# A change to a kernel

A Trainium2 kernel in raw Bass. Each change is traced through the code before it is run; then its result is given, and at the end why.

## The inputs

From the reference program:

~~~python
kernel_name = 'mk_seq_preln_d1_jaxref_r4_9157f5'
~~~

The reference program's inputs, by name, type and shape:

~~~text
L0_attn_hidden_states: float32 [2, 1024, 512]
L0_attn_residual: float32 [2, 512, 512]
L0_attn_W_in: float32 [512, 2368]
L0_attn_conv_w: float32 [1280, 4]
L0_attn_conv_b: float32 [1280]
L0_attn_A_log: float32 [64]
L0_attn_D: float32 [64]
L0_attn_dt_bias: float32 [64]
L0_attn_norm_w: float32 [1024]
L0_attn_W_out: float32 [1024, 512]
L0_attn_mup_vector: float32 [2368]
L0_ffn_gate_w: float32 [1408, 512]
L0_ffn_up_w: float32 [1408, 512]
L0_ffn_down_w: float32 [512, 1408]
L0_ffn_gate_s: float32 [1408]
L0_ffn_up_s: float32 [1408]
L0_ffn_down_s: float32 [512]
~~~

## The kernel

This version passes the check below. Parts that the changes do not touch are left out, as marked.

~~~python
import concourse.bass as bass
from concourse import mybir
from contextlib import ExitStack
import numpy as np
F32 = mybir.dt.float32
F32R = mybir.dt.float32r
I32 = mybir.dt.int32
I16 = mybir.dt.int16
ACT = mybir.ActivationFunctionType
ALU = mybir.AluOpType
P = 128
BATCH, LEN, HID = 2, 1024, 512
# ... lines 13 to 19 left out
ZT = D_SSM // P
# ... lines 21 to 25 left out
GROUPS = 4
GH = HEADS // GROUPS
RING = GROUPS
LOWEST = -104.0
EVENTS = 10
PIECES = EVENTS + ZT // 2
# ... lines 32 to 52 left out
class Handover:
    def __init__(self, nc, ctx, x1_dram, gate_w, up_w, down_w, gate_c, up_c, down_c):
# ... lines 55 to 75 left out
        with ExitStack() as place:
            self.ring, self.state = sb(place, "ring", [P, RING, GH, Q]), sb(place, "state", [P, BATCH, D_SSM])
        self.h_hi = sb(ctx, "h_hi", [P, MT, BT], F32R)
        sb(ctx, "past_state", [P, RING * GH * Q + BATCH * D_SSM - MT * BT])
        with ExitStack() as place:
            self.xpad, self.sz = sb(place, "xpad", [P, HEADS, 2 * HEAD]), sb(place, "sz", [P, ZT, BATCH, P])
            self.rows, self.xw = sb(place, "rows", [P, D_SSM]), sb(place, "xw", [P, D_SSM])
# ... lines 83 to 119 left out
def mixer_phase(nc, x, w_in, w_out, packed, cum_dram, whole_dram, x1_dram, mlp_packed, down_s, hand, second):
    with ExitStack() as ctx:
# ... lines 122 to 126 left out
        ring, state, xpad, sz, rows, xw, cx = hand.ring, hand.state, hand.xpad, hand.sz, hand.rows, hand.xw, hand.cx
# ... lines 128 to 130 left out
        skip = sb("skip", [P, ZT, P])
        sq = sb("sq", [P, ZT, P])
        g_hi, g_lo = sb("g_hi", [P, ZT, P], F32R), sb("g_lo", [P, ZT, P], F32R)
        xin = sb("xin", [P, BATCH, HID])
        xres = hand.res
# ... lines 136 to 165 left out
        raw_in = [sem(f"raw_in{n}") for n in range(PIECES)]
        hi_made, lo_made = sem("hi_made"), sem("lo_made")
# ... lines 168 to 170 left out
        ring_in = [sem(f"ring_in{n}") for n in range(RING)]
# ... lines 172 to 188 left out
        update_made, state_faded, state_made = sem("update_made"), sem("state_faded"), sem("state_made")
        skip_made, y_made, gate_made, g_hi_made, g_split, squared, sq_folded = (
            sem("skip_made"), sem("y_made"), sem("gate_made"), sem("g_hi_made"), sem("g_split"), sem("squared"),
            sem("sq_folded"))
        ss_made, gvar_made, gvar_eps, rs_made, out_made, x1_made = (
            sem("ss_made"), sem("gvar_made"), sem("gvar_eps"), sem("rs_made"), sem("out_made"), hand.x1_made)
        x_by_block = x.rearrange("b (i p) h -> i p b h", p=P)
        x_by_step = x.rearrange("b (c t) h -> c b t h", t=Q)
        x1_by_step = x1_dram.rearrange("b (c t) h -> c b t h", t=Q)
        w_in_t = w_in.rearrange("(k p) n -> p k n", p=P)
        w_out_t = w_out.rearrange("(k p) n -> p k n", p=P)
        log_c = log1p_coefficients()
        def event_tiles(e):
            if e == 0:
                return [PT - 1]
            if e == 1:
                return [2 * ZT, 2 * ZT + 1]
            if e < 6:
                return [ZT + 2 * (e - 2), ZT + 2 * (e - 2) + 1]
            return [2 * (e - 6), 2 * (e - 6) + 1]
        def win(m):
            if m < ZT:
                return [w[:, :, m * P:(m + 1) * P] for w in hand.win_z]
            return [w[:, :, (m - ZT) * P:(m - ZT + 1) * P] for w in hand.win_x]
        def by_k(t, k):
            return t.rearrange("p (k n) -> p k n", k=k)
        landing = [ring[:, n, :, :].rearrange("p g t -> p (g t)") for n in range(RING)]
# ... lines 216 to 223 stand in the diff
                at = tiles[0] - (0 if tiles[0] < ZT else ZT)
                cols = slice(at * P, (at + len(tiles)) * P)
                hi, lo = hand.win_z if tiles[0] < ZT else hand.win_x
                return hi[:, :, cols], lo[:, :, cols], by_k(landing[n], KT)[:, :, 0:len(tiles) * P]
            k = slice(2 * (n - EVENTS), 2 * (n - EVENTS) + 2)
            return wout_hi[:, k, :], wout_lo[:, k, :], by_k(landing[n], 2)
        CONV_ORDER = [ZT, ZT + 1] + list(range(ZT))
        N_TAPS = CT * (TAPS - 1)
        def tap_at(m, k):
            n = CONV_ORDER.index(m)
            return 6 * (n // 2) + 2 * (k - 1) + n % 2
        flat = "p g t -> p (g t)"
        def col(at):
            return consts[:, at:at + 1]
        def half(b):
            return slice(b * Q, (b + 1) * Q)
        def cx_step(m, j):
            return cx[:, m, BATCH * j:BATCH * (j + 1), :].rearrange("p b t -> p (b t)")
        mlp = second(nc, ctx, hand, ps_g=[ps_out[:], ps_proj[0][:]], ps_u=[ps_x[:, BT:2 * BT], ps_proj[1][:]],
                     ps_t=[ps_tok[:], ps_x[:, 0:BT]], ps_o=[ps_y[:, 0:BT], ps_y[:, BT:2 * BT]])
        block = ctx.enter_context(nc.Block())
        @block.sync
        def _(sp):
            sp.dma_start(xin[:], x_by_block[0]).then_inc(x_in, 16)
            sp.dma_start(consts[:], packed).then_inc(consts_in, 16)
            for n in range(PIECES):
                raw = piece(n)[2]
# ... lines 251 to 254 left out
                elif n < EVENTS:
                    at = event_tiles(n)[0] * P
                    sp.dma_start(raw, w_in_t[:, :, at:at + 2 * P]).then_inc(raw_in[n], 16)
                else:
                    k = 2 * (n - EVENTS)
# ... lines 260 to 281 left out
            def load_res(i, j, first):
                if first:
                    sp.wait_ge(lo_made, PIECES)
                else:
                    sp.wait_ge(x1_out[j], 32 * i)
                for b in range(BATCH):
                    sp.dma_start(xres[half(b), j, :],
                                 x_by_step[bass.ds(STEPS * i + j, 1), b, :, :].rearrange("a t h -> (a t) h")).then_inc(xres_in[j], 16)
            def store_x1(i, j):
                sp.wait_ge(x1_made, STEPS * i + j + 1)
                for b in range(BATCH):
                    sp.dma_start(x1_by_step[STEPS * i + j, b, :, :], xres[half(b), j, :]).then_inc(x1_out[j], 16)
# ... lines 294 to 307 left out
            def load_low_rows(i):
                sp.wait_ge(carry_added, STEPS * i + 1)
                src, width = hand.low_part(3 * (i - 1) + 1)
                sp.dma_start(rows[:, 0:width], src).then_inc(hand.low_in_parts[1], 16)
# ... lines 312 to 321 left out
            def body(i, first, last):
# ... lines 323 to 359 left out
                if i == BLOCKS - 2:
                    sp.wait_ge(projected, EVENTS * i + EVENTS + 6)
# ... lines 362 to 367 left out
            sp.wait_ge(lo_made, LANDED_RING)
# ... lines 369 to 372 left out
            body(0, True, False)
            for i in range(1, BLOCKS - 1):
                body(i, False, False)
            body(BLOCKS - 1, False, True)
            sp.wait_ge(projected, EVENTS * BLOCKS)
# ... lines 378 to 398 left out
        def _(pool):
# ... lines 400 to 427 left out
            pool.wait_ge(lo_made, LANDED_PAD)
# ... lines 429 to 450 left out
            def fold_squares(c):
                pool.wait_ge(squared, c + 1)
                for f, n in enumerate(FOLDS):
                    if f > 0:
                        pool.wait_ge(sq_folded, len(FOLDS) * c + f)
                    pool.tensor_tensor(sq[:, 0:n, :], sq[:, 0:n, :], sq[:, n:2 * n, :], ALU.add).then_inc(sq_folded, 1)
# ... lines 457 to 468 left out
            def last_skip():
                pool.wait_ge(y_made, LAST)
                pool.tensor_tensor(skip[:].rearrange("p m (b t) -> p m b t", b=BATCH), cx[:, 0:ZT, BATCH:, :],
                                   consts[:, C_D:C_D + ZT].unsqueeze(2).unsqueeze(3).to_broadcast([P, ZT, BATCH, Q]),
                                   ALU.mult).then_inc(skip_made, 1)
            def body(i, first, last):
# ... lines 475 to 503 left out
            body(0, True, False)
            for i in range(1, BLOCKS - 1):
                body(i, False, False)
            body(BLOCKS - 1, False, True)
# ... lines 508 to 513 left out
        def _(act):
            act.wait_ge(consts_in, 16)
            act.activation(neg_a[:], col(C_ALOG), ACT.Exp).then_inc(a_made, 1)
            def weight_hi(n):
                act.wait_ge(raw_in[n], 32 if n == 0 else 16)
                hi, lo, raw = piece(n)
                if n < EVENTS:
                    act.activation(hi, raw, ACT.Copy).then_inc(hi_made, 1)
                    return
                for k in range(2):
                    made = act.activation(hi[:, k, :], raw[:, k, :], ACT.Copy, scale=col(C_NW + 2 * (n - EVENTS) + k))
                made.then_inc(hi_made, 1)
            def norm_hi(j, b):
                act.wait_ge(xn_turned, 2 * j + b + 1)
                act.activation(xn_hi[:, :, b * P:(b + 1) * P], ps_proj[b][:].rearrange("p (k t) -> p k t", k=KT),
                               ACT.Copy).then_inc(xn_hi_made, 1)
            def evacuate(j, e):
                act.wait_ge(projected, EVENTS * j + e + 1)
# ... lines 532 to 568 left out
            def first_taps(j, tiles):
                lo, hi = min(tiles), max(tiles) + 1
                act.wait_ge(evacuated, EVENTS * j + (2 if lo >= ZT else 3 + lo // 2))
# ... lines 572 to 579 left out
                act.wait_ge(halo_in, (CT // 2) * j + CONV_ORDER.index(lo) // 2 + 1)
# ... lines 581 to 583 left out
            def conv_silu(j, tiles):
                for m in tiles:
                    act.wait_ge(tap_made, N_TAPS * j + tap_at(m, TAPS - 1) + 1)
                    act.activation(cx[:, m, :, :], cx[:, m, :, :], ACT.Silu).then_inc(conv_made, 1)
            def keep_halo(j):
                act.wait_ge(tap_made, N_TAPS * (j + 1))
                act.activation(cin[:, :, 0:BATCH, 0:TAPS - 1], cin[:, :, BATCH:, Q:], ACT.Copy).then_inc(halo_kept, 1)
            def keep_tok(c):
                act.wait_ge(tok_turned, c + 1)
                act.activation(tok[:], ps_tok[:, 0:P], ACT.Copy).then_inc(tok_kept, 1)
            def keep_tokd(i, j):
                c = STEPS * i + j
                act.wait_ge(tokd_turned, c + 1)
                act.activation(tokd[:, j, :, :].rearrange("p n h -> p (n h)"), ps_tokd, ACT.Copy).then_inc(tokd_kept, 1)
            def clamp(c, g):
                act.wait_ge(diffed, GROUPS * c + g + 1)
                act.activation(ring[:, g, :, :], ring[:, g, :, :], ACT.Relu).then_inc(clamped, 1)
            def fade(c, g):
                act.wait_ge(clamped, GROUPS * c + g + 1)
                act.activation(ring[:, g, :, :], ring[:, g, :, :], ACT.Exp, scale=-1.0).then_inc(faded, 1)
            def make_skip(i, j):
                act.wait_ge(conv_made, CT * (i + 1))
                act.wait_ge(y_made, STEPS * i + j)
                for m in range(ZT):
                    made = act.activation(skip[:, m, :], cx_step(m, j), ACT.Copy, scale=col(C_D + m))
                made.then_inc(skip_made, 1)
            def gate_hi(c):
                act.wait_ge(gate_made, c + 1)
                if c < LAST:
                    act.wait_ge(out_made, c)
                act.activation(g_of(c)[0][:, :, :].rearrange("p m (b t) -> p m b t", b=BATCH), ps_y_by_tile, ACT.Copy).then_inc(g_hi_made, 1)
            def square(c):
                act.wait_ge(g_split, c + 1)
                act.wait_ge(ss_made, c)
                if c == 0:
                    act.wait_ge(lo_made, LANDED_SQ)
                act.activation(sq[:].rearrange("p m (b t) -> p m b t", b=BATCH), ps_y_by_tile, ACT.Square).then_inc(squared, 1)
            def mean_square(c, j):
                act.wait_ge(ss_made, c + 1)
                act.wait_ge(rs_made, c)
                act.activation(gvar[:, j:j + 1], ps_ss, ACT.Copy, scale=1.0 / D_SSM).then_inc(gvar_made, 1)
            def mlp_norm_hi(t):
# ... lines 626 to 640 stand in the diff
                fade(c, 1)
# ... lines 642 to 673 stand in the diff
                    square(c - 1)
                else:
                    square(c - 1)
                    evacuate(i + 1, 1)
                    clamp(c, 2)
# ... lines 679 to 684 stand in the diff
                if not last:
                    evacuate(i + 1, 3)
                    first_taps(i + 1, CONV_ORDER[0:2])
                if last:
                    mlp_norm_hi(0)
                    mlp_norm_hi(1)
                else:
                    make_skip(i, 1)
                    first_taps(i + 1, CONV_ORDER[2:4])
                    first_taps(i + 1, CONV_ORDER[4:6])
                    make_run(i + 1)
                    evacuate(i + 1, 4)
                    first_taps(i + 1, CONV_ORDER[6:8])
                    conv_silu(i + 1, CONV_ORDER[0:4])
                    evacuate(i + 1, 5)
                mean_square(c - 1, 0)
                if not last:
                    first_taps(i + 1, CONV_ORDER[8:10])
                    conv_silu(i + 1, CONV_ORDER[4:8])
                    conv_silu(i + 1, CONV_ORDER[8:10])
                    keep_halo(i + 1)
                    keep_tokd(i + 1, 0)
                gate_hi(c)
            weight_hi(0)
            weight_hi(1)
            norm_hi(0, 0)
            norm_hi(0, 1)
            for n in range(2, 6):
                weight_hi(n)
            act.wait_ge(zeroed, 7)
            evacuate(0, 0)
            evacuate(0, 1)
            first_taps(0, CONV_ORDER[0:2])
            evacuate(0, 2)
            first_taps(0, CONV_ORDER[2:4])
            weight_hi(6)
            make_run(0)
            evacuate(0, 3)
            first_taps(0, CONV_ORDER[4:6])
            weight_hi(7)
            evacuate(0, 4)
            first_taps(0, CONV_ORDER[6:8])
            evacuate(0, 5)
# ... lines 728 to 739 stand in the diff
            body(BLOCKS - 1, False, True)
            c = STEPS * BLOCKS - 1
            square(c)
            mlp_norm_hi(2)
            mlp_norm_hi(3)
            mean_square(c, 1)
            mlp.scalar(act)
        @block.vector
        def _(dve):
            def weight_lo(n):
                dve.wait_ge(hi_made, n + 1)
                hi, lo, raw = piece(n)
                if n < EVENTS:
                    dve.tensor_tensor(lo, raw, hi, ALU.subtract).then_inc(lo_made, 1)
                    return
                for k in range(2):
                    made = dve.scalar_tensor_tensor(lo[:, k, :], raw[:, k, :], col(C_NW + 2 * (n - EVENTS) + k),
                                                    hi[:, k, :], ALU.mult, ALU.subtract)
                made.then_inc(lo_made, 1)
            def norm_stats(j):
                dve.wait_ge(x_in, 16 * j + 16)
                for b in range(BATCH):
                    dve.bn_stats(stats[:, b, :], xin[:, b, :]).then_inc(stats_made, 1)
                dve.wait_ge(stats_made, 2 * j + 2)
                dve.sem_inc(stats_seen, 1)
                for b in range(BATCH):
                    dve.bn_aggr(moments[:, b, :], stats[:, b, :]).then_inc(moments_made, 1)
            def normalise(j):
                dve.wait_ge(rstd_made, j + 1)
                for b in range(BATCH):
                    dve.tensor_scalar(xin[:, b, :], xin[:, b, :], moments[:, b, 0:1], rstd[:, b:b + 1],
                                      ALU.subtract, ALU.mult).then_inc(xn_made, 1)
            def norm_lo(j, b):
                dve.wait_ge(xn_hi_made, 2 * j + b + 1)
                t = slice(b * P, (b + 1) * P)
                dve.tensor_tensor(xn_lo[:, :, t], ps_proj[b][:].rearrange("p (k t) -> p k t", k=KT), xn_hi[:, :, t],
                                  ALU.subtract).then_inc(xn_split, 1)
            def soft(j, n):
                dve.wait_ge(soft_step, LOGN * j + n)
                dve.scalar_tensor_tensor(dt_p[:], dt_p[:], log_c[LOGN - 1 - n], dt_e[:], ALU.add, ALU.mult).then_inc(soft_step, 1)
# ... lines 780 to 792 left out
            def conv_tap(j, tiles, k):
                for m in tiles:
                    if k == 1:
                        dve.wait_ge(tap_first, CT * j + CONV_ORDER.index(m) + 1)
# ... lines 797 to 803 left out
            def mask_cb(c):
                dve.wait_ge(cb_summed, c + 1)
                if c == 0:
                    dve.wait_ge(filled, 4)
                dve.tensor_tensor(ps_cb, ps_cb, causal[:], ALU.mult).then_inc(cb_made, 1)
# ... lines 809 to 821 left out
            def make_xpad(i, j):
                c = STEPS * i + j
                dve.wait_ge(x_turned, c + 1)
                dve.wait_ge(tokd_kept, c + 1)
                dve.wait_ge(ring_free, GROUPS * c)
                dve.wait_ge(xw_made, c)
                for odd in range(2):
                    dve.tensor_tensor(xpad_half(odd), by_head_half(ps_x[:], odd), pick(tokd[:, j, DT, :], odd),
                                      ALU.mult).then_inc(xpad_made, 1)
            def scale_carry(i, j):
                c = STEPS * i + j
                dve.wait_ge(carry_made, c)
                dve.wait_ge(carry_added, c - 1)
                dve.tensor_tensor(rows[:].rearrange(by_head, d=HEAD), ps_x[:].rearrange(by_head, d=HEAD), spread_heads(j, RUN),
                                  ALU.mult).then_inc(carry_scaled, 1)
            def mix(c, g):
                dve.wait_ge(faded, GROUPS * c + g + 1)
                dve.wait_ge(cb_made, c + 1)
                dve.tensor_tensor(ring[:, g, :, :], ring[:, g, :, :], ps_cb.unsqueeze(1).to_broadcast([P, GH, Q]),
                                  ALU.mult).then_inc(mixed, 1)
            def update_state(c, h):
                dve.wait_ge(update_made, 2 * c + h + 1)
                s, new = state[:, :, h * 512:(h + 1) * 512], ps_x[:].rearrange("p (b n) -> p b n", b=BATCH)
                if c == 0:
                    dve.tensor_copy(s, new).then_inc(state_made, 1)
                    return
                dve.wait_ge(state_faded, c)
                dve.tensor_tensor(s, s, new, ALU.add).then_inc(state_made, 1)
            def make_y(c):
                dve.wait_ge(ring_free, GROUPS * (c + 1))
                dve.wait_ge(skip_made, c + 1)
                dve.tensor_tensor(ps_y_by_tile, ps_y_by_tile, skip[:].rearrange("p m (b t) -> p m b t", b=BATCH),
                                  ALU.add).then_inc(y_made, 1)
            def gate(i, j):
                dve.wait_ge(y_made, STEPS * i + j + 1)
                dve.wait_ge(evacuated, EVENTS * i + EVENTS)
                dve.tensor_tensor(ps_y_by_tile, ps_y_by_tile, sz[:, :, :, half(j)], ALU.mult).then_inc(gate_made, 1)
            def gate_lo(c):
                dve.wait_ge(g_hi_made, c + 1)
                hi, lo = g_of(c)
                dve.tensor_tensor(lo[:, :, :].rearrange("p m (b t) -> p m b t", b=BATCH), ps_y_by_tile,
                                  hi[:, :, :].rearrange("p m (b t) -> p m b t", b=BATCH), ALU.subtract).then_inc(g_split, 1)
            def make_x1(c):
                i, j = divmod(c, STEPS)
                dve.wait_ge(out_made, c + 1)
                dve.wait_ge(rs_made, c + 1)
# ... lines 868 to 917 stand in the diff
                    mask_cb(c)
                    gate_lo(c - 1)
                    make_x1(c - 2)
                    scale_carry(i, 1)
                    for g in range(GROUPS):
                        mix(c, g)
                    make_y(c)
                    gate(i, 1)
                    mlp_stats(1)
                    gate_lo(c)
                    mlp_norm_lo(0)
                    mlp_norm_lo(1)
                    mlp_normalise(2)
# ... lines 931 to 940 stand in the diff
                mix(c, 0)
# ... lines 942 to 947 stand in the diff
                make_d(i + 1)
                make_cum(i + 1)
                conv_taps(i + 1, CONV_ORDER[0:2])
                conv_taps(i + 1, CONV_ORDER[2:4])
                update_state(c, 0)
                conv_taps(i + 1, CONV_ORDER[4:6])
                conv_taps(i + 1, CONV_ORDER[6:8])
                conv_taps(i + 1, CONV_ORDER[8:10])
                update_state(c, 1)
                make_y(c)
                gate(i, 1)
            def low_halves_max(n, raw):
                low = raw.bitcast(I16).rearrange("p (n half) -> p n half", half=2)[:, :, 0]
                dve.tensor_reduce(hand.low_max[:, n:n + 1], low, mybir.AxisListType.X, ALU.max,
                                  apply_absolute_value=True).then_inc(hand.low_max_made, 1)
            def low_max(i, n):
                dve.wait_ge(hand.low_in_parts[n], 16 * i)
                part = 3 * (i - 1) + n
                raw = (xin[:].rearrange("p b h -> p (b h)"), rows, hand.low_buf)[n]
                low_halves_max(part, raw[:, 0:hand.low_part(part)[1]])
            def all_low_max():
                dve.wait_ge(hand.low_max_made, LOW_PARTS)
                dve.tensor_reduce(hand.low_all[:], hand.low_max[:], mybir.AxisListType.X, ALU.max,
                                  apply_absolute_value=True).then_inc(hand.low_all_made, 1)
            def any_low():
                dve.wait_ge(hand.low_in, 16)
                dve.tensor_reduce(hand.low_any[:], hand.low_row[:], mybir.AxisListType.X, ALU.max,
# ... lines 975 to 989 left out
                                  ALU.subtract, ALU.mult).then_inc(hand.xn_made, 1)
            def mlp_norm_lo(t):
                dve.wait_ge(hand.xhi_made, t + 1)
                dve.tensor_tensor(hand.xn_lo[:, :, t * P:(t + 1) * P], ps_proj[t % 2][:].rearrange("p (k t) -> p k t", k=KT),
                                  hand.xn_hi[:, :, t * P:(t + 1) * P], ALU.subtract).then_inc(hand.split, 1)
            mlp.vector_ahead(dve)
            norm_stats(0)
            weight_lo(0)
            normalise(0)
            weight_lo(1)
            norm_lo(0, 0)
            norm_lo(0, 1)
            for n in range(2, 6):
                weight_lo(n)
            for n in range(1, LOGN):
                soft(0, n)
            make_dt(0, opening=True)
            dve.wait_ge(a_negated, 1)
            make_d(0)
            dve.wait_ge(filled, 2)
            make_cum(0, opening=True)
            conv_taps(0, CONV_ORDER[0:2])
            conv_taps(0, CONV_ORDER[2:4])
            weight_lo(6)
            conv_taps(0, CONV_ORDER[4:6])
            weight_lo(7)
            conv_taps(0, CONV_ORDER[6:8])
            conv_taps(0, CONV_ORDER[8:10])
            weight_lo(8)
            dve.wait_ge(zeroed, 8)
            body(0, True, False)
            for i in range(1, BLOCKS - 1):
                body(i, False, False)
            body(BLOCKS - 1, False, True)
            make_x1(STEPS * BLOCKS - 2)
            mlp_norm_lo(2)
            mlp_norm_lo(3)
            make_x1(STEPS * BLOCKS - 1)
            mlp.vector(dve)
        @block.tensor
        def _(pe):
            def turn_xn(j, b, opening=False):
                pe.wait_ge(xn_made, 2 * j + b + 1)
                if not opening:
                    pe.wait_ge(evacuated, EVENTS * j - 1 + b)
                for k in range(KT):
                    made = pe.transpose(ps_proj[b][:, k * P:(k + 1) * P], xin[:, b, k * P:(k + 1) * P], eye[:])
                made.then_inc(xn_turned, 1)
            def project(j, e, halves=(0, 1)):
                tiles = event_tiles(e)
                for h in halves[:len(tiles)]:
                    if h == 0 and e < 2:
                        pe.wait_ge(xn_split, 2 * j + 2)
                    elif h == 0:
                        pe.wait_ge(evacuated, EVENTS * j + e - 1)
                    m = tiles[h]
                    out = ps_proj[e % 2][:, h * TOK:(h + 1) * TOK]
                    hi, lo = win(m)
                    for k in range(KT):
                        pe.matmul(out, hi[:, k, :], xn_hi[:, k, :], start=(k == 0), stop=False)
                        pe.matmul(out, hi[:, k, :], xn_lo[:, k, :], start=False, stop=False)
                        made = pe.matmul(out, lo[:, k, :], xn_hi[:, k, :], start=False, stop=(k == KT - 1))
                    if m == tiles[-1]:
                        made.then_inc(projected, 1)
            def turn_tokd(i, j):
                c = STEPS * i + j
                pe.wait_ge(to_end_made, i + 1)
                pe.wait_ge(dt_made, i + 1)
                pe.wait_ge(run_made, i + 1)
                pe.wait_ge(tokd_kept, c)
                if j == 1:
                    pe.wait_ge(mixed, GROUPS * c)
                elif c >= 2:
                    pe.wait_ge(gvar_made, c - 1)
                for n in range(4):
                    for b in range(BATCH):
                        made = pe.matmul(ps_tokd[half(b), n * HEADS:(n + 1) * HEADS], dts[half(b), n, half(j)], eye[half(b), half(b)],
                                         start=True, stop=True)
                made.then_inc(tokd_turned, 1)
# ... lines 1069 to 1075 left out
            def sum_cb(i, j):
                pe.wait_ge(tok_kept, STEPS * i + j + 1)
                for b in range(BATCH):
                    made = pe.matmul(ps_cb[half(b), :], cx[:, ZT, BATCH * j + b, :], cx[:, ZT + 1, BATCH * j + b, :], start=True, stop=True)
                made.then_inc(cb_summed, 1)
# ... lines 1081 to 1095 left out
            def add_carry(c):
                pe.wait_ge(carry_scaled, c)
                pe.wait_ge(squared, c)
                for m in range(ZT):
                    for b in range(BATCH):
                        made = pe.matmul(ps_y[:, b * 512 + m * Q:b * 512 + (m + 1) * Q], rows[half(b), m * P:(m + 1) * P], eye[half(b), half(b)],
# ... lines 1102 to 1124 left out
            def project_out(c, tiles=range(ZT)):
                if tiles[0] == 0:
# ... lines 1127 to 1129 left out
                    if isinstance(c, int) and c == 0:
                        pe.wait_ge(lo_made, PIECES)
                hi, lo = g_of(c)
                for k in tiles:
                    pe.matmul(out_of(c), hi[:, k, :], wout_hi[:, k, :], start=(k == 0), stop=False)
                    pe.matmul(out_of(c), hi[:, k, :], wout_lo[:, k, :], start=False, stop=False)
                    made = pe.matmul(out_of(c), lo[:, k, :], wout_hi[:, k, :], start=False, stop=(k == ZT - 1))
                if tiles[-1] == ZT - 1:
                    made.then_inc(out_made, 1)
            def sum_squares(c):
                pe.wait_ge(sq_folded, len(FOLDS) * (c + 1))
                pe.wait_ge(mixed, min(GROUPS * (c + 2), GROUPS * STEPS * BLOCKS))
                if c % STEPS == 1 and c < STEPS * BLOCKS - 1:
                    pe.wait_ge(tokd_kept, c + 3)
                pe.matmul(ps_ss, sq[:, 0, :], ones[:], start=True, stop=True).then_inc(ss_made, 1)
            def mlp_turn(t):
                pe.wait_ge(hand.xn_made, t + 1)
                if t >= 2:
                    pe.wait_ge(hand.split, t - 1)
                else:
                    pe.wait_ge(evacuated, EVENTS * BLOCKS)
                for k in range(KT):
                    made = pe.transpose(ps_proj[t % 2][:, k * P:(k + 1) * P], (xin if t < 2 else hand.xin)[:, t, k * P:(k + 1) * P], eye[:])
                made.then_inc(hand.turned, 1)
            FIRST_HALF, SECOND_HALF = range(0, ZT // 2), range(ZT // 2, ZT)
            def body(i, first, last):
                c = STEPS * i
# ... lines 1157 to 1176 stand in the diff
                    turn_xn(i + 1, 1)
                if not first:
                    sum_squares(c - 1)
                update(c, 1)
                group(c, 3)
                if not last:
                    project(i + 1, 0)
                if not first:
                    project_out(c - 1, SECOND_HALF)
                c = STEPS * i + 1
                turn_tok(i, 1)
                if not last:
                    project(i + 1, 1)
                turn_x(i, 1)
                if last:
                    mlp_turn(0)
                    mlp_turn(1)
                if not last:
                    project(i + 1, 2)
                sum_cb(i, 1)
                carry(i, 1)
                if last:
                    project_out(c - 1, FIRST_HALF)
                if not last:
                    project(i + 1, 3)
                add_carry(c)
                if last:
# ... lines 1204 to 1209 left out
                if not last:
                    project(i + 1, 4)
                group(c, 1)
                if not last:
                    update(c, 0)
                    project(i + 1, 5)
# ... lines 1216 to 1221 left out
                if not last:
                    turn_tokd(i + 1, 0)
                project_out(c - 1, SECOND_HALF)
                if not last:
                    project(i + 1, 6)
                    project(i + 1, 7)
# ... lines 1228 to 1230 left out
            for e in range(8):
                pe.wait_ge(lo_made, e + 1)
                project(0, e)
                if e == 5:
                    turn_tokd(0, 0)
            pe.wait_ge(zeroed, 8)
            body(0, True, False)
            for i in range(1, BLOCKS - 1):
                body(i, False, False)
            body(BLOCKS - 1, False, True)
# ... lines 1241 to 1247 left out
class Second:
    def __init__(self, nc, ctx, out, hand, ps_g, ps_u, ps_t, ps_o):
# ... lines 1250 to 1280 left out
        def sync(sp):
            for free in stored:
                sp.sem_inc(free, AHEAD)
            def body(j, first, last):
                for t in range(TT):
                    if t == 1 and not (first or last):
                        sp.wait_ge(turned, TT * j + TT)
                        load_x(sp, j + 1)
                    sp.wait_ge(stored[t % 2], AHEAD + 16 * (2 * j + t // 2))
                    sp.dma_start(res[:, t % 2, :], x_by_block[bass.ds(j, 1), :, t, :].rearrange("a p h -> (a p) h")).then_inc(res_in[t % 2], 16)
                    if t >= 1:
                        store(j, t - 1)
                if last:
                    store_half(j, 0)
                    store_half(j, 1)
                else:
                    store(j, TT - 1)
# ... lines 1298 to 1307 left out
            body(0, True, False)
            with sp.Fori(1, NB - 1) as j:
                body(j, False, False)
            body(NB - 1, False, True)
# ... lines 1312 to 1315 left out
        def gpsimd(pool):
# ... lines 1317 to 1321 left out
            def body(j, first, last):
                if not (first or last):
                    norm_scale(j + 1)
                for t in range(TT):
                    pool.wait_ge(down_scaled, AHEAD + TT * j + t + 1)
                    pool.wait_ge(res_in[t % 2], 16 * (2 * j + t // 2 + 1))
                    cols = half_cols(0) if last and t == TT - 1 else slice(0, HID)
                    pool.tensor_tensor(res[:, t % 2, cols], res[:, t % 2, cols], hidden[:, t % 2, cols], ALU.add).then_inc(out_ready, 1)
            norm_scale(1)
            body(0, True, False)
            with pool.Fori(1, NB - 1) as j:
                body(j, False, False)
            body(NB - 1, False, True)
        def scalar(act):
            def norm_hi(j, t):
                act.wait_ge(turned, TT * j + t + 1)
                act.activation(xn_hi[:, :, t_cols(t)], ps_t[t % 2].rearrange("p (k t) -> p k t", k=KT), ACT.Copy).then_inc(xhi_made, 1)
            def body(j, first, last):
                for m in range(MT):
                    n = MT * j + m
                    act.wait_ge(gu_made, n + 1)
                    if m >= 2:
                        act.wait_ge(hidden_made, AHEAD + n - 1)
                    else:
                        act.wait_ge(hidden_made, AHEAD + MT * j)
                    act.activation(silu_g[:, m % 2, :], ps_g[m % 2], ACT.Silu, scale=scales[:, m:m + 1]).then_inc(silu_made, 1)
                    act.wait_ge(hidden_made, AHEAD + n + 1)
                    act.activation(h_hi[:, m, :], hidden[:, m % 2, :], ACT.Copy).then_inc(hhi_made, 1)
                if not last:
                    for t in range(TT):
                        norm_hi(j + 1, t)
            act.wait_ge(scales_in, 32)
            body(0, True, False)
            with act.Fori(1, NB - 1) as j:
                body(j, False, False)
            body(NB - 1, False, True)
# ... lines 1358 to 1360 left out
        def vector(dve):
# ... lines 1362 to 1369 left out
            def normalise(j):
                dve.wait_ge(rstd_made, j + 2)
                for t in range(TT):
                    dve.tensor_scalar(xin[:, t, :], xin[:, t, :], moments[:, t, 0:1], rstd[:, t:t + 1],
                                      ALU.subtract, ALU.mult).then_inc(xn_made, 1)
            def norm_lo(j, t):
                dve.wait_ge(xhi_made, TT * j + t + 1)
                dve.tensor_tensor(xn_lo[:, :, t_cols(t)], ps_t[t % 2].rearrange("p (k t) -> p k t", k=KT),
                                  xn_hi[:, :, t_cols(t)], ALU.subtract).then_inc(split, 1)
# ... lines 1379 to 1396 left out
            def body(j, first, last):
                for m in range(MT):
# ... lines 1399 to 1410 left out
                    if m == (8 if first else 5) and not last:
                        normalise(j + 1)
                dve.wait_ge(h_split, MT * j + MT)
                scale_down(j, 0)
                if not last:
                    norm_lo(j + 1, 0)
                    norm_lo(j + 1, 1)
                scale_down(j, 1)
                if not last:
                    norm_lo(j + 1, 2)
                    norm_lo(j + 1, 3)
# ... lines 1422 to 1427 left out
            body(0, True, False)
            with dve.Fori(1, NB - 1) as j:
                body(j, False, False)
            body(NB - 1, False, True)
# ... lines 1432 to 1545 left out
~~~

## The check

Each version is built for the chip and then run in the instruction-level simulator with its race detector on. The run must end, and the outputs must be finite and agree with the reference within bounds. A version can fail by a data race, a semaphore race, a deadlock, NaN or inf, wrong values, a read of memory that it has not written, or a refusal by the build. The simulator fills memory that was never written with NaN and refuses most reads of bytes that still belong to an earlier tile.

## Change 1, to the kernel above

~~~diff
--- before.py
+++ after.py
@@ -216,8 +216,8 @@
         landing += [xpad[:, n:n + 32, :].rearrange("p h d -> p (h d)") for n in (0, 32)]
         for n in range(2):
             landing += [sz[:, 4 * n:4 * n + 4, :, :].rearrange("p m b t -> p (m b t)"), state[:, n, :]]
-        landing += [rows[:]] + [t[:].rearrange("p m t -> p (m t)") for t in (skip, sq, xres)]
-        LANDED_RING, LANDED_PAD, LANDED_SKIP, LANDED_SQ = RING, RING + 2, EVENTS + 2, EVENTS + 3
+        landing += [skip[:].rearrange("p m t -> p (m t)"), rows[:]] + [t[:].rearrange("p m t -> p (m t)") for t in (sq, xres)]
+        LANDED_RING, LANDED_PAD, LANDED_SKIP, LANDED_SQ = RING, RING + 2, EVENTS + 1, EVENTS + 3
         def piece(n):
             if n < EVENTS:
                 tiles = event_tiles(n)
@@ -626,15 +626,38 @@
                 act.wait_ge(hand.turned, t + 1)
                 act.activation(hand.xn_hi[:, :, t * P:(t + 1) * P], ps_proj[t % 2][:].rearrange("p (k t) -> p k t", k=KT),
                                ACT.Copy).then_inc(hand.xhi_made, 1)
-            def body(i, first, last):
+            def opening_step():
+                clamp(0, 0)
+                fade(0, 0)
+                clamp(0, 1)
+                fade(0, 1)
+                weight_hi(EVENTS - 1)
+                clamp(0, 2)
+                fade(0, 2)
+                clamp(0, 3)
+                fade(0, 3)
+                weight_hi(EVENTS)
+                evacuate(0, 8)
+                weight_hi(EVENTS + 1)
+                evacuate(0, 9)
+                keep_tokd(0, 1)
+                norm_hi(1, 0)
+                norm_hi(1, 1)
+                act.wait_ge(lo_made, LANDED_SKIP)
+                make_skip(0, 0)
+                evacuate(1, 0)
+                gate_hi(0)
+                keep_tok(1)
+                clamp(1, 0)
+                clamp(1, 1)
+                weight_hi(EVENTS + 2)
+            def first_step(i, last):
                 c = STEPS * i
-                if not first:
-                    evacuate(i, 6)
+                evacuate(i, 6)
                 clamp(c, 0)
                 clamp(c, 1)
-                if not first:
-                    square(c - 1)
-                    evacuate(i, 7)
+                square(c - 1)
+                evacuate(i, 7)
                 keep_tok(c)
                 fade(c, 0)
                 clamp(c, 2)
@@ -642,32 +665,24 @@
                 clamp(c, 3)
                 fade(c, 2)
                 fade(c, 3)
-                if first:
-                    weight_hi(EVENTS)
-                else:
-                    make_skip(i, 0)
+                make_skip(i, 0)
                 evacuate(i, 8)
                 keep_tokd(i, 1)
                 evacuate(i, 9)
-                if first:
-                    weight_hi(EVENTS + 1)
                 if not last:
                     norm_hi(i + 1, 0)
                     norm_hi(i + 1, 1)
-                if first:
-                    for n in range(EVENTS + 2, PIECES):
-                        weight_hi(n)
-                    act.wait_ge(lo_made, LANDED_SKIP)
-                    make_skip(i, 0)
-                else:
-                    mean_square(c - 1, 1)
+                mean_square(c - 1, 1)
                 clamp(c + 1, 0)
                 clamp(c + 1, 1)
                 if not last:
                     evacuate(i + 1, 0)
                 gate_hi(c)
+                keep_tok(c + 1)
+            def body(i, first, last):
+                if not first:
+                    first_step(i, last)
                 c = STEPS * i + 1
-                keep_tok(c)
                 fade(c, 0)
                 if last:
                     clamp(c, 2)
@@ -679,6 +694,8 @@
                 fade(c, 1)
                 if not last:
                     evacuate(i + 1, 2)
+                if first:
+                    weight_hi(EVENTS + 3)
                 clamp(c, 3)
                 fade(c, 2)
                 fade(c, 3)
@@ -728,12 +745,12 @@
             first_taps(0, CONV_ORDER[8:10])
             keep_tokd(0, 0)
             weight_hi(8)
-            conv_silu(0, CONV_ORDER[0:6])
+            conv_silu(0, CONV_ORDER)
+            keep_halo(0)
+            keep_tok(0)
             evacuate(0, 6)
-            conv_silu(0, CONV_ORDER[6:10])
-            keep_halo(0)
             evacuate(0, 7)
-            weight_hi(9)
+            opening_step()
             body(0, True, False)
             for i in range(1, BLOCKS - 1):
                 body(i, False, False)
@@ -868,50 +885,64 @@
                 dve.wait_ge(xres_in[j], 32 * i + 32)
                 dve.scalar_tensor_tensor(xres[:, j, :], out_of(c), rs[:, j:j + 1], xres[:, j, :],
                                          ALU.mult, ALU.add).then_inc(x1_made, 1)
-            def body(i, first, last):
+            def opening_step():
+                make_xpad(0, 0)
+                mask_cb(0)
+                mix(0, 0)
+                mix(0, 1)
+                weight_lo(EVENTS - 1)
+                mix(0, 2)
+                mix(0, 3)
+                norm_stats(1)
+                update_state(0, 0)
+                normalise(1)
+                weight_lo(EVENTS)
+                norm_lo(1, 0)
+                norm_lo(1, 1)
+                update_state(0, 1)
+                make_y(0)
+                gate(0, 0)
+                make_xpad(0, 1)
+                weight_lo(EVENTS + 1)
+                gate_lo(0)
+                weight_lo(EVENTS + 2)
+                for n in range(1, 4):
+                    soft(1, n)
+            def first_step(i, last):
                 c = STEPS * i
                 if i - 1 in LOOKED:
                     low_max(i - 1, 0)
-                if not first:
-                    gate_lo(c - 1)
+                gate_lo(c - 1)
                 make_xpad(i, 0)
                 if i - 1 in LOOKED:
                     low_max(i - 1, 1)
                 mask_cb(c)
-                if first:
-                    weight_lo(9)
-                else:
-                    make_x1(c - 2)
+                make_x1(c - 2)
                 mix(c, 0)
-                if not first:
-                    scale_carry(i, 0)
+                scale_carry(i, 0)
                 for g in range(1, GROUPS):
                     mix(c, g)
                 if not last:
                     norm_stats(i + 1)
                     normalise(i + 1)
-                if first:
-                    weight_lo(EVENTS)
                 update_state(c, 0)
                 if last:
                     mlp_stats(0)
                     mlp_normalise(0)
                     mlp_normalise(1)
-                if first:
-                    weight_lo(EVENTS + 1)
-                if not last:
+                else:
                     norm_lo(i + 1, 0)
                     norm_lo(i + 1, 1)
                 update_state(c, 1)
-                if first:
-                    for n in range(EVENTS + 2, PIECES):
-                        weight_lo(n)
                 make_y(c)
                 gate(i, 0)
                 if i - 1 in LOOKED:
                     low_max(i - 1, 2)
                 if last:
                     all_low_max()
+            def body(i, first, last):
+                if not first:
+                    first_step(i, last)
                 c = STEPS * i + 1
                 if last:
                     make_xpad(i, 1)
@@ -931,10 +962,11 @@
                     mlp_normalise(3)
                     any_low()
                     return
-                gate_lo(c - 1)
-                for n in range(1, 4):
-                    soft(i + 1, n)
-                make_xpad(i, 1)
+                if not first:
+                    gate_lo(c - 1)
+                    for n in range(1, 4):
+                        soft(i + 1, n)
+                    make_xpad(i, 1)
                 mask_cb(c)
                 if not first:
                     make_x1(c - 2)
@@ -942,6 +974,8 @@
                 scale_carry(i, 1)
                 for g in range(1, GROUPS):
                     mix(c, g)
+                if first:
+                    weight_lo(EVENTS + 3)
                 for n in range(4, LOGN):
                     soft(i + 1, n)
                 make_dt(i + 1)
@@ -1157,20 +1191,24 @@
                 turn_tok(i, 0)
                 turn_x(i, 0)
                 if first:
+                    sum_cb(i, 0)
                     pe.wait_ge(lo_made, EVENTS - 1)
                 project(i, 8)
-                sum_cb(i, 0)
                 if not first:
+                    sum_cb(i, 0)
                     carry(i, 0)
                     project_out(c - 1, FIRST_HALF)
                     add_carry(c)
                 group(c, 0)
                 group(c, 1)
                 update(c, 0)
-                turn_tokd(i, 1)
                 if first:
                     pe.wait_ge(lo_made, EVENTS)
-                project(i, 9)
+                    project(i, 9)
+                    turn_tokd(i, 1)
+                else:
+                    turn_tokd(i, 1)
+                    project(i, 9)
                 group(c, 2)
                 if not last:
                     turn_xn(i + 1, 0)
~~~

### Trace

1. Hunks in order.
 - Landing list: piece 10 moves to `skip`, piece 11 to `rows`. LANDED_SKIP goes from 12 to 11.
 - Scalar: an `opening_step` for step 0, and `first_step` for later blocks. `keep_tok(c + 1)` moves to the end of the first half. `weight_hi(EVENTS + 3)` moves into the second half of block 0.
 - Scalar prologue: `conv_silu` runs whole, then `keep_halo(0)`, `keep_tok(0)`, evacuations 6 and 7.
 - Vector: `opening_step`/`first_step`. `weight_lo` 9 to 12 are in the opening and 13 follows the mixes of step 1.
 - Tensor, block 0 only: `sum_cb(0,0)` precedes `project(0,8)`, and `project(0,9)` precedes `turn_tokd(0,1)`.

2. Landing indices. `PIECES = EVENTS + ZT // 2` is 14 with ZT = 8, which the eight z tiles of events 6 to 9 support. The list is ring 0-3, xpad 4-5, sz/state/sz/state 6-9, then skip 10, rows 11, sq 12, xres 13. `lo_made` 11 means that piece 10 is split, so the new LANDED_SKIP matches skip. LANDED_SQ = 13 means that piece 12 is split, so it still matches sq. Skip and rows hold 1024 fp32 per partition, the size that `by_k(raw, 2)` wants.

3. Does `rows` lose its guard? Its first writer after the landing is `scale_carry(0,1)`, in block 0's second half. Vector runs `weight_lo(11)` earlier on the same queue, and that waits for `hi_made` 12, so scalar's read is over too. `load_low_rows` comes later still, behind `carry_added`. Rows is covered.

4. Skip: scalar reads raw in `weight_hi(10)`, and vector reads it in `weight_lo(10)`. `make_skip(0,0)` stands behind `act.wait_ge(lo_made, LANDED_SKIP)`. Vector reaches `weight_lo(10)` after `normalise(1)` without needing the skip; only `make_y(0)` needs it, and that comes later. There is neither an overwrite nor a cycle.

5. State and sz. `update_state(0,0)` writes state for both batches, over pieces 7 and 9. `weight_lo(EVENTS - 1)` precedes it on vector, and its `hi_made` 10 covers scalar. `evacuate(0,8)` writes sz over piece 8's half; it waits `projected` 9, and `project(0,8)` waits `lo_made` 9. Both hold.

6. Are pieces split in number order, as counting waits require? Scalar runs 0-5, 6, 7, 8, 9 (opening), 10, 11, 12, then 13 in the body. Vector has the same sequence, so every `hi_made, n + 1` names the right piece. Evacuations also stay in order: 0-5, 6, 7, 8, 9, then (1,0), (1,1).

7. Prologue cycle? `keep_tok(0)` now precedes `evacuate(0,6)`. It needs `turn_tok(0,0)`, which follows `project(0,7)`; of scalar's evacuations that waits only for `evacuated` 6, meaning events 0 to 5, already issued. `sum_cb(0,0)` waits `tok_kept` 1. Then `project(0,8)` waits `evacuated` 7, which scalar gives right after `keep_tok(0)`. `turn_tok`'s own waits are left out; nothing printed makes it wait for evacuation 6.

8. Step 0, middle. Vector's `mix(0,0)` needs `cb_made` 1 from `mask_cb(0)`, which waits for `cb_summed` 1 from `sum_cb(0,0)`, now earlier. `mix(0,1)` needs `faded` 2; scalar then runs `weight_hi(9)` and vector `weight_lo(9)`, making `lo_made` 10. Tensor passes groups 0 and 1 on `mixed`, runs update, then `project(0,9)`, needing `lo_made` 10 and `evacuated` 8. `turn_tokd(0,1)` waits `mixed` 4; mixes 2 and 3 depend on clamps and fades that scalar issues next. Scalar's `evacuate(0,9)` before `keep_tokd(0,1)` agrees with the new tensor order.

9. Could `sum_cb(0,0)` or `turn_tokd(0,1)` collide in PSUM? The Trainium skill's PSUM page forbids two engines on one bank and quadrant, reads included. For the first, `tok_kept` 1 also follows scalar's `keep_tokd(0,0)` on a strict FIFO queue. For the second, `mixed` 4 closes vector's reads of `ps_cb`. No new overlap appears.

10. Step 0, end. `norm_stats(1)` precedes `update_state(0,0)`, which needs only the update already issued. `turn_xn(1,0)` waits `xn_made` 3 and `evacuated` 9; `turn_xn(1,1)` waits `evacuated` 10, issued before scalar's `norm_hi`. `norm_lo(1,0)` and `norm_lo(1,1)` give `xn_split` 4, `project(1,0)` runs, and scalar evacuates (1,0). `make_y(0)` has `ring_free` 4 and `skip_made` 1; `gate(0,0)` has `evacuated` 10; `gate_hi(0)` follows.

11. `make_xpad(0,1)` now precedes `gate_lo(0)`. It needs `x_turned` 2, from `turn_x(0,1)` after `turn_tok(0,1)` and `project(1,1)`; `project(1,1)` needs `xn_split` 4, done. `turn_x`'s waits are not printed; its buffer `ps_x` is last read by `update_state(0,1)`, issued earlier. Then `weight_lo(11)`, `gate_lo(0)` and `weight_lo(12)` run; the last needs `weight_hi(12)`, behind `clamp(1,1)`. The old scalar order put those clamps before `gate_hi(0)`, so the pool differences feeding them did not need `gate_lo(0)`.

12. Step 1 of block 0. `square(0)` needs `g_split` 1 and `lo_made` 13, both supplied before vector's mixes. `add_carry(1)` needs `squared` 1 and `carry_scaled` 1. `weight_hi(13)` follows `evacuate(1,2)`, from `project(1,2)`, ahead of `carry`. `weight_lo(13)` follows `mix(1,3)`. Vector's body for `first` skips `gate_lo`, soft 1-3 and `make_xpad`, all done once in the opening.

13. `lo_made` 14 now comes late: who waits for it? `project_out(0)` on tensor does. The mixes of step 1 need only clamps, fades and `sum_cb(0,1)`, not that projection, so no printed cycle results. `load_res(..., first)` on sync also waits `lo_made, PIECES`. Were it issued before the ring loads of step 1, sync would block clamps that `weight_lo(13)` depends on. Its call is among left-out lines, so this remains open and is not a finding. The xres data itself is safe behind that wait.

14. Later blocks: `first_step` followed by body gives the former non-first sequences, with `keep_tok(c + 1)` in the same place. In the last block the `else` takes `norm_lo` only when not last, as before. `mean_square(c - 1, 1)` stays.

15. Forecast: no printed line yields a fault. The riskiest new access is `make_skip(0,0)` writing skip, where piece 10 now lands; the wait on `lo_made` 11 closes it. The remaining doubt is a hang through sync's unseen `load_res` placement. A pass is expected.

Verdict before the run: it passes the check (chance of passing: 74 in 100).

### Result

The version deadlocked.

~~~text
DeadlockException: Deadlock detected!
simulate(): machine quiescent with 46 timeline(s) still parked — deadlock:
  core 0 I-1412: parked on SemWait { wait: SyncWait { sync_type: semaphore, id: 167, ant_name: Some("projected"), wait_mode: sem_ge_imm, wait_value: Some(10), wait_reg: None }, receive_overhead_ns: 8 }
  core 0 I-3134: parked on SemWait { wait: SyncWait { sync_type: semaphore, id: 187, ant_name: Some("cb_summed"), wait_mode: sem_ge_imm, wait_value: Some(2), wait_reg: None }, receive_overhead_ns: 7 }
  core 0 I-5096: parked on SemWait { wait: SyncWait { sync_type: semaphore, id: 198, ant_name: Some("mixed"), wait_mode: sem_ge_imm, wait_value: Some(1), wait_reg: None }, receive_overhead_ns: 29 }
[cut]
~~~

## Trying a fix

The first three of 46 parked timelines are printed; the rest is cut. The change moves vector's step 0 into `opening_step()`, but no line of vector calls it. Its `body(0, True, False)` now skips `first_step` and begins at c = 1, so after `dve.wait_ge(zeroed, 8)` comes `mask_cb(1)`: `cb_summed` >= 2. Tensor has done only `sum_cb(0, 0)`; the wait for `mixed` >= 1 fits its `group(0, 0)`, since `mix(0, 0)` never ran. `project(0, 9)` stands behind that group, so scalar's `evacuate(0, 9)` waits for `projected` >= 10. Scalar calls its own `opening_step()`, and tensor needs none. The repair must run vector's opening once, after `weight_lo(8)` and the `zeroed` wait and before `body(0, True, False)`, where step 0 formerly began.

~~~diff
--- before.py
+++ after.py
@@ -1052,4 +1052,5 @@
             weight_lo(8)
             dve.wait_ge(zeroed, 8)
+            opening_step()
             body(0, True, False)
             for i in range(1, BLOCKS - 1):
~~~

The call supplies `mask_cb(0)`, four mixes and `weight_lo` 9 to 12, so `mixed` reaches 4, `projected` can reach 10 and `sum_cb(0, 1)` can follow. Splits then run 8, 9 to 12, 13 without a gap. The remaining risk is a hidden second hang: `lo_made` 14 comes only after `mix(1, 3)`, and `load_res` on sync waits for it at a place not printed. That lowers confidence somewhat, but a pass is likely. Chance of passing: 86 in 100.

The patched version passed the check.

The run confirms the missing call and the order of splits with it in place. The patch cures the fault; the patched version was not run on a chip. It adds no wait beyond the change's own and gives up nothing of the change. The feared hang at `load_res` did not appear. Scalar already has its call, so the printed code shows no other place to mend.

## Why change 1 failed

The deciding rule comes from the code: a `wait_ge` passes only when enough increments have been issued and have arrived, and a function that is defined but not called issues none. Before the change, vector's `body(0, True, False)` itself ran the first half of block 0 through its `if first:`, `if not last:` and unconditional lines, so no separate call was needed. A chip would hang as well (not run).

The trace in hindsight. Step 3 went wrong first: "Vector runs `weight_lo(11)` earlier on the same queue". It took the body of vector's `opening_step` as issued because the function was defined, and no step looked for its call site. The scalar hunk shows `+            opening_step()`; no vector hunk does.

The same false premise carries steps 4 and 5, which lean on `weight_lo(10)` and `weight_lo(EVENTS - 1)`, step 6 ("Vector has the same sequence"), and steps 8 to 11. In step 8, `lo_made` 10 never occurs. Step 12 states the premise outright: "all done once in the opening". In fact `lo_made` stops at 9 and `xn_split` at 2. Step 13's "`lo_made` 14 now comes late" and step 15's "no printed line yields a fault" are false too: `lo_made` 14 never comes, and the missing call can be seen in the printed code.

Step 13's open doubt about `load_res` was not the cause; the patched version shows no hang there in the simulator.

To carry over. When a change moves instructions into a new function on one or more engine queues, find the call on each of these queues before tracing the function's body. A definition issues no instruction, and each queue whose instructions were moved needs its own call.
